# A change to a kernel

A Trainium2 kernel in raw Bass. Each change is traced through the code before it is run; then its result is given, and at the end why.

## The inputs

The reference program's inputs, by name, type and shape:

~~~text
L0_attn_x: float32 [1, 2048, 128]
L0_attn_W_in: float32 [2564, 128]
L0_attn_dw_weight: float32 [256, 4]
L0_attn_dw_bias: float32 [256]
L0_attn_W_out: float32 [128, 256]
L0_attn_skip: float32 [256]
L0_attn_dt_bias: float32 [4]
L0_attn_theta_raw: float32 [4, 128]
L0_attn_k_raw: float32 [4, 128]
L0_ffn_router_w: float32 [128, 8]
L0_ffn_router_b: float32 [8]
L0_ffn_sw1: float32 [128, 256]
L0_ffn_sb1: float32 [256]
L0_ffn_sw2: float32 [256, 128]
L0_ffn_sb2: float32 [128]
L0_ffn_rw1: float32 [8, 128, 256]
L0_ffn_rb1: float32 [8, 256]
L0_ffn_rw2: float32 [8, 256, 128]
L0_ffn_rb2: float32 [8, 128]
~~~

## The kernel

This version passes the check below. Parts that the changes do not touch are left out, as marked.

~~~python
from contextlib import ExitStack
import concourse.bass as bass
from concourse import mybir
F32 = mybir.dt.float32
ALU = mybir.AluOpType
ACT = mybir.ActivationFunctionType
AX = mybir.AxisListType
T, DM = 2048, 128
NH, HD, NS = 4, 64, 128
DI = NH * HD
TAPS = 4
NE, NX, HF = 8, 9, 256
TS = 128
GT = 4
NT, NG = T // TS, T // (TS * GT)
KP = GT * NH
GC = GT * TS
# ... lines 18 to 32 left out
UNITS = tuple((g, 0, GT) for g in range(NG - 1)) + ((NG - 1, 0, GT // 2), (NG - 1, GT // 2, GT))
EARLY, LAST = NG - 1, NG
# ... lines 35 to 43 left out
A_STATS, A_XN, A_XNT, A_ROUTER, A_WEIGHTS, A_ADDS = KP - 2, KP - 1, KP, KP + 1, KP + 3, KP + 4
# ... lines 45 to 49 left out
(F_STATS, F_XN, F_XNT, F_LOGITS, F_EXP, F_LOG1P, F_ROWS, F_BCAST, F_LOG, F_SCAN, F_CENTRE) = (
# ... lines 51 to 58 left out
def build(nc, x, w_inT, dw_wT, dw_bT, w_outT, skipT_in, dt_bias, theta_rawT, k_rawT,
          router_w, router_b, sw1, sb1T, sw2, sb2, rw1, rb1T, rw2, rb2, out):
    ctx = ExitStack()
    with ctx:
        def sb(name, *shape, dtype=F32):
            return ctx.enter_context(nc.sbuf_tensor(name, list(shape), dtype))
        def sem(name):
            return ctx.enter_context(nc.semaphore(name))
        winT = sb("winT", DM, 2 * DI + NH + 4 * NH * NS)
        taps = sb("taps", DM, TAPS, DI)
        biasu = sb("biasu", 128, 2)
        woT = sb("woT", 128, 2, DM)
        skipT = sb("skipT", 128, 2)
        dtbb = sb("dtbb", 128, NH)
        theta = sb("theta", NS, NH)
        avec = sb("avec", NS, NH)
        kvec = sb("kvec", NS, NH)
        sgt = sb("sgt", NS, 4 * NH)
        rw = sb("rw", DM, NE)
        rb = sb("rb", 128, NE)
        w1 = sb("w1", DM, NX, HF)
        b1 = sb("b1", 128, NX, 2)
        w2 = sb("w2", 128, NX, 2, DM)
        b2 = sb("b2", NX, DM)
        ident = sb("ident", 128, 128)
        before = sb("before", 128, NE, NE)
        causal = sb("causal", TS, TS)
        ones = sb("ones", 128, 1)
        keep = sb("keep", NS, KP * MID)
        eps_l2 = sb("eps_l2", 128, 1)
        mhalf = sb("mhalf", 128, 8)
        xr = [sb(f"xr{i}", 128, GT, DM) for i in range(3)]
        xn = sb("xn", 128, GT, DM)
        xnTs = [sb(f"xnT{i}", DM, HALO + GC) for i in range(2)]
# ... lines 93 to 98 stand in the diff
        ab = sb("ab", NS, 2 * PC)
        DTN = 1
        szT = sb("szT", 128, 2, GC)
        uT = sb("uT", 128, 2, GC)
        us = sb("us", 128, GT, DI)
        pr = sb("pr", NS, 4 * PC)
        hist = sb("hist", NS, RING * ST)
        start = sb("start", NS, ST)
        tp = sb("tp", NS, 2 * ST)
        tf = [sb(f"tf{i}", 128, GT * NE * NE) for i in range(2)]
        dtr = tf[1][0:KP, 0:TS]
        lraw, lx, le, lp0, lp1 = (tf[0][:, i * KP:(i + 1) * KP] for i in range(5))
        lp = [lp0, lp1]
        sqs = sb("sqs", NS, 2 * 4 * TS)
        squares = lambda t, i: t[:, i * 4 * TS:(i + 1) * 4 * TS].rearrange("p (j t) -> p j t", j=4)
        sq = [squares(sqs, 0), squares(sqs, 1), squares(hist, 0), squares(hist, 1), squares(hist, 2)]
        NSQ = len(sq)
        mm = [sb(f"mm{i}", NS, 4, 2, TS) for i in range(2)]
        big = sb("big", 128, 16 * 2 * TS)
        part = lambda i: big[:, i * 2 * TS:(i + 1) * 2 * TS].rearrange("p (i t) -> p i t", i=2)
        wt = [part(i) for i in range(8)]
        vt = [sb(f"vt{i}", NS, 2, TS) for i in range(2)]
        vts = [part(8 + i) for i in range(8)]
        gtm = sb("gtm", TS, 8 * TS)
        gts = [gtm[:, i * TS:(i + 1) * TS] for i in range(8)]
        rrow = sb("rrow", 128, 2, TS)
        nsq = sb("nsq", 128, 2, NH)
        rinv = sb("rinv", 128, 2, NH)
# ... lines 127 to 140 left out
        xnT2 = sb("xnT2", DM, GC)
# ... lines 142 to 159 left out
        RR = bank("RR")
# ... lines 161 to 167 left out
        ln_var, ln_rstd, ln_xn = sem("ln_var"), sem("ln_rstd"), sem("ln_xn")
        h_ready, h_free = sem("h_ready"), sem("h_free")
# ... lines 170 to 181 left out
        r_done, tail_done, rts_done, rt_done, z_done, y1_done, op_done, x2_done, xi_done = (sem(s) for s in
            ("r_done", "tail_done", "rts_done", "rt_done", "z_done", "y1_done", "op_done", "x2_done",
# ... lines 184 to 187 left out
        def coef2(f, kind, second):
            slot = MID + 1 + second if f else MID - second
            return view(ab, kind * PC + slot, (SL, KP), (2 if f else -2, DS))
        c1 = lambda f, second: coef2(f, 1 - f, second)
# ... lines 192 to 197 left out
        def fill_part(fill_op, scratch, i0, n, part):
            row = lambda f, comp, out: view(pr, comp * 2 * PC + (MID + 2 * i0 + out if f else MID - 2 * i0 - out),
                                            (SL, 2 * KP), (2 if f else -2, n))
            coef = lambda f, kind: view(ab, kind * PC + (MID + 1 + 2 * i0 if f else MID - 2 * i0),
# ... lines 202 to 206 left out
            if what == 1:
                fill_op(row(f, f, 1), row(f, f, 0), tmp(f), ALU.subtract)
# ... lines 209 to 216 left out
        LN1, LN2 = 0, 1
        def ln_index(kind, g):
            if kind == LN1:
                return max(2 * g - 1, 0)
            return 2 * g + 2 if g < NG - 1 else NG + g
        acc_before = lambda u, e: NX * (GT * UNITS[u][0] + UNITS[u][1]) + e * (UNITS[u][2] - UNITS[u][1])
        whole = lambda u: u < EARLY
        banks_of = lambda u: GV if u == EARLY else YY
        hh_of = lambda u, n: hh[n % 2] if whole(u) else hh_half[n % 2]
        USE = {}
        def plan(*name):
            USE[name] = len(USE)
        def plan_early(g, k):
            if k == F_XNT:
                plan("xnT", g)
# ... lines 232 to 242 left out
        for g in range(NG):
            for k in range(MID_STEPS):
# ... lines 245 to 255 left out
                else:
                    if k == A_XNT:
                        plan("xnT2", EARLY)
                    if k == A_ROUTER:
                        plan("router", EARLY)
                    if k >= A_ROUTER:
                        plan("hidden", EARLY, k - A_ROUTER)
            if g + 1 < NG:
                plan("u", g + 1, 1)
                plan("z", g + 1, 1)
                plan("xnT2", g)
# ... lines 267 to 273 left out
        for e in range(A_IN_LOOP, NE):
            plan("hidden", EARLY, e)
        plan("xnT2", LAST)
        plan("w9T", EARLY)
        plan("hidden", EARLY, NE)
        plan("router", LAST)
        for e in range(NX):
            if e == NE:
                plan("w9T", LAST)
            plan("hidden", LAST, e)
        h_read_of = lambda *name: USE[name] + 1
        @block.sync
        def _(sp):
            xv = x.rearrange("o (g c t) d -> (o g) t c d", g=NG, c=GT)
            ov = out.rearrange("o (g c t) d -> (o g) t c d", g=NG, c=GT)
            def dma_x(g):
                if g >= 3:
                    sp.wait_ge(st_out, 16 * (g - 2))
                sp.dma_start(xr[g % 3][:], xv[g]).then_inc(ld_x[g], 16)
# ... lines 293 to 316 left out
            for u, (g, c0, c1) in enumerate(UNITS):
                sp.wait_ge(acc, acc_before(u, NX))
                sp.dma_start(ov[g][:, c0:c1], xr[g % 3][:, c0:c1]).then_inc(st_out, 16)
                if g + 3 < NG:
                    dma_x(g + 3)
            sp.wait_ge(st_out, 16 * len(UNITS))
        LD_S, LD_U, LD_W, LD_F = 3 * 16, 2 * 16, 4 * 16, 11 * 16
        @block.tensor
        def _(pe):
            uses = [0]
            def h_bank(*name):
                n = USE[name]
# ... lines 329 to 333 left out
            def norm_T(kind, g):
                pe.wait_ge(ln_xn, ln_index(kind, g) + 1)
                hb = h_bank("xnT" if kind == LN1 else "xnT2", g)
                for c in range(*(UNITS[g][1:] if kind == LN2 else (0, GT))):
                    last = pe.transpose(hb[:, c * TS:(c + 1) * TS], xn[:, c, :], ident[:])
                last.then_inc(h_ready, 1)
            def front_early(g, k):
                if k == F_XNT:
                    norm_T(LN1, g)
                if k == F_LOGITS:
                    pe.wait_ge(h_free, h_read_of("xnT", g))
                    hb = h_bank("logits", g)
                    for c in range(GT):
                        last = pe.matmul(hb[:, NH * c:NH * c + NH],
                                         xnTs[g % 2][:, HALO + c * TS:HALO + (c + 1) * TS],
                                         winT[:, COL_DT:COL_DT + NH], start=True, stop=True)
                    last.then_inc(h_ready, 1)
                if k == F_ROWS:
                    pe.wait_ge(dt_done, g + 1)
                    hb = h_bank("rows", g)
                    pe.transpose(hb[0:KP, 0:TS], dtts[g % 2][:], ident[:]).then_inc(h_ready, 1)
                if 0 <= k - F_BCAST < NH:
                    h = k - F_BCAST
                    pe.wait_ge(h_free, h_read_of("rows", g))
                    hb = h_bank("bcast", g, h)
                    for c in range(GT):
                        row = NH * c + h
                        last = pe.matmul(hb[:, c * TS:(c + 1) * TS], ident[0:KP, row:row + 1].broadcast_to([KP, 128]),
                                         dtr, start=True, stop=True)
                    last.then_inc(h_ready, 1)
            def front_late(g, what, i):
# ... lines 365 to 385 left out
                last.then_inc(h_ready, 1)
            def router(u):
                pe.wait_ge(h_free, h_read_of("xnT2", u))
                hb = h_bank("router", u)
                for c in range(*UNITS[u][1:]):
                    last = pe.matmul(hb[:, NE * c:NE * c + NE], xnT2[:, c * TS:(c + 1) * TS], rw[:],
                                     start=True, stop=True)
                last.then_inc(h_ready, 1)
            def router_T(u):
                pe.wait_ge(w9_done, u + 1)
                hb = h_bank("w9T", u)
                for c in range(*UNITS[u][1:]):
                    last = pe.transpose(hb[0:NX, c * TS:(c + 1) * TS], w9[:, c, :], ident[:])
                last.then_inc(h_ready, 1)
            def hidden(u, e):
                if whole(u):
                    for i in range(2):
                        hb = h_bank("hidden", u, e, i)
                        pe.matmul(hb[:], w1[:, e, i * 128:(i + 1) * 128], xnT2[:], start=True, stop=True)\
                            .then_inc(h_ready, 1)
                else:
                    hb = h_bank("hidden", u, e)
                    if e == 0:
                        pe.wait_ge(h_free, h_read_of("xnT2", u))
                    cols = slice(UNITS[u][1] * TS, UNITS[u][2] * TS)
                    for i in range(2):
                        last = pe.matmul(hb[:, i * 2 * TS:(i + 1) * 2 * TS], w1[:, e, i * 128:(i + 1) * 128],
                                         xnT2[:, cols], start=True, stop=True)
                    last.then_inc(h_ready, 1)
            def expert_out(u, e):
                pe.wait_ge(h_free, h_read_of("hidden", u, e, 1) if whole(u) else h_read_of("hidden", u, e))
# ... lines 417 to 422 stand in the diff
                    pe.wait_ge(gm_done, NT * NH)
                    pe.wait_ge(vt_done, NT * NH)
                yb = banks_of(u)[n % 2]
                for c in range(c0, c1):
                    to = slice((c - c0) * TS, (c - c0 + 1) * TS)
                    for i in range(2):
                        last = pe.matmul(yb[:, to], h[:, i, to], w2[:, e, i, :],
                                         start=(i == 0), stop=(i == 1 and e != NE))
                    if e == NE:
                        last = pe.matmul(yb[:, to], w9T[:, c * TS:(c + 1) * TS], b2[:], start=False, stop=True)
                last.then_inc(y_ready, 1)
            def proj(q):
                g, k = divmod(q, KP)
                c, h = divmod(k, NH)
                if q >= 2:
                    pe.wait_ge(mul_done, q - 1)
                b = BC[q % 2]
                xt = xnTs[g % 2][:, HALO + c * TS:HALO + (c + 1) * TS]
                for j in range(4):
                    col = COL_BC + h * 4 * NS + (0, 2, 1, 3)[j] * NS
                    last = pe.matmul(b[:, j * TS:(j + 1) * TS], winT[:, col:col + NS], xt, start=True, stop=True)
                last.then_inc(bc_ready, 1)
            def sums(tile):
                q = NH * tile
                hb = h_bank("sums", tile)
                pe.wait_ge(sq_done, q + NH)
                for i in range(2):
# ... lines 450 to 452 left out
                last.then_inc(h_ready, 1)
# ... lines 454 to 464 left out
            def norms_back(tile):
# ... lines 466 to 469 left out
                last.then_inc(h_ready, 1)
            def norms_C(tile):
# ... lines 472 to 476 left out
                last.then_inc(h_ready, 1)
            def tail(tile):
                pe.wait_ge(ub_done, tile + 1)
                pe.wait_ge(vt_done, NH * (tile + 1))
                if tile:
                    pe.wait_ge(z_done, tile)
# ... lines 483 to 524 left out
            for k in range(MID_STEPS):
                front_early(0, k)
# ... lines 527 to 533 left out
            for g in range(NG):
                for k in range(MID_STEPS):
# ... lines 536 to 553 left out
                    if g + 1 < NG:
                        front_early(g + 1, k)
# ... lines 556 to 558 left out
                    else:
                        if k == A_XNT:
                            norm_T(LN2, EARLY)
                        if k == A_ROUTER:
                            router(EARLY)
                        if k >= A_ROUTER:
                            hidden(EARLY, k - A_ROUTER)
                        if k > A_ROUTER:
                            expert_out(EARLY, k - A_ROUTER - 1)
                if g + 1 < NG:
                    front_late(g + 1, "u", 1)
                    front_late(g + 1, "z", 1)
                    norm_T(LN2, g)
# ... lines 572 to 575 left out
                            router_T(g)
                        hidden(g, e)
                        if e:
                            expert_out(g, e - 1)
                    expert_out(g, NE)
            for e in range(A_IN_LOOP, NE):
                hidden(EARLY, e)
                expert_out(EARLY, e - 1)
            norm_T(LN2, LAST)
            router_T(EARLY)
            hidden(EARLY, NE)
            expert_out(EARLY, NE - 1)
            router(LAST)
            hidden(LAST, 0)
            expert_out(EARLY, NE)
            for e in range(1, NX):
                if e == NE:
                    router_T(LAST)
                hidden(LAST, e)
                expert_out(LAST, e - 1)
            expert_out(LAST, NE)
        @block.scalar
        def _(act):
            uses = [0]
            def h_read(*name):
                n = USE[name]
                assert n == uses[0]
                uses[0] += 1
# ... lines 604 to 609 stand in the diff
                    xt = xnTs[g % 2]
                    if g:
                        act.wait_ge(h_free, h_read_of("xnT", g - 1))
                        act.activation(xt[:, 0:HALO], xnTs[(g - 1) % 2][:, GC:GC + HALO], ACT.Copy)
                    act.activation(xt[:, HALO:HALO + GC], hb[:], ACT.Copy).then_inc(h_free, 1)
                if k == F_LOGITS:
                    hb = h_read("logits", g)
                    act.activation(lraw, hb[:, 0:KP], ACT.Copy).then_inc(h_free, 1)
                if k == F_EXP:
                    act.wait_ge(dt_e, g + 1)
                    act.activation(le, lx, ACT.Exp).then_inc(dt_exp, 1)
                if k == F_ROWS:
                    hb = h_read("rows", g)
                    act.activation(dtr, hb[0:KP, 0:TS], ACT.Copy).then_inc(h_free, 1)
                if 0 <= k - F_BCAST < NH:
                    h = k - F_BCAST
                    hb = h_read("bcast", g, h)
                    if h == 0 and g:
                        act.wait_ge(de_done, g)
                        act.wait_ge(fill, FILL_OPS * g)
                    act.activation(den_of(h), hb[:].rearrange("p (c f t) -> p c f t", c=GT, f=2), ACT.Identity,
                                   bias=kvec[:, h:h + 1], scale=avec[:, h:h + 1])
                    act.activation(view(ab, DTN + h * SL, (NH * SL, GT), (1, TS)), by_tile(hb[:]), ACT.Copy)\
                        .then_inc(h_free, 1)
                if k == F_LOG:
                    act.wait_ge(den_done, NH * (g + 1))
                    act.activation(lden[:], lden[:], ACT.Ln, bias=1.0).then_inc(ln_den, 1)
            def inverse_den(g):
# ... lines 638 to 640 left out
                act.activation(powers(PC), logs, ACT.Exp, scale=-1.0).then_inc(inv_den, 1)
            def running_den(g):
                act.activation(powers(0), logs, ACT.Exp).then_inc(de_done, 1)
            def front_late(g, what, i):
# ... lines 645 to 648 left out
                if what == "u":
                    if g:
                        act.wait_ge(op_done, before)
                    for j in range(2):
                        last = act.activation(uT[:, j, tiles], by_half(hb)[:, j, :], ACT.Silu, bias=biasu[:, j:j + 1])
# ... lines 654 to 673 left out
            def pair(q):
# ... lines 675 to 678 left out
                if q >= NSQ:
                    act.wait_ge(h_ready, h_read_of("sums", (q - NSQ) // NH))
# ... lines 681 to 695 left out
            def norms_copy(tile):
# ... lines 697 to 699 left out
                act.activation(nsq[:], view(hb, 0, (TS, 2), (32, NH)), ACT.Identity, bias=eps_l2[:]).then_inc(h_free, 1)
# ... lines 701 to 712 left out
            def norm2(u):
                hb = h_read("xnT2", u)
                g, c0, c1 = UNITS[u]
                if 0 < u < LAST:
                    act.wait_ge(y_ready, NX * u)
                act.activation(xnT2[:, c0 * TS:c1 * TS], hb[:, c0 * TS:c1 * TS], ACT.Copy).then_inc(h_free, 1)
            def router_read(u):
                hb = h_read("router", u)
                g, c0, c1 = UNITS[u]
                act.activation(lg[:, c0:c1], hb[:, c0 * NE:c1 * NE].rearrange("p (c e) -> p c e", e=NE), ACT.Copy)\
                    .then_inc(h_free, 1)
            def router_exp(u):
                g, c0, c1 = UNITS[u]
                act.wait_ge(lg_c, u + 1)
                act.activation(el[:, c0:c1], ls[:, c0:c1], ACT.Exp).then_inc(el_done, 1)
            def router_T(u):
                hb = h_read("w9T", u)
                cols = slice(UNITS[u][1] * TS, UNITS[u][2] * TS)
                act.activation(w9T[:, cols], hb[0:NX, cols], ACT.Copy).then_inc(h_free, 1)
            def gelus(u, e):
                n = u * NX + e
                h = hh_of(u, n)
                hb = h_read("hidden", u, e, 0) if whole(u) else h_read("hidden", u, e)
                if n >= 2:
                    act.wait_ge(y_ready, n - 1)
                if whole(u):
                    act.activation(h[:, 0, :], hb[:], ACT.Gelu, bias=b1[:, e, 0:1]).then_inc(h_free, 1)
                    hb = h_read("hidden", u, e, 1)
                    act.activation(h[:, 1, :], hb[:], ACT.Gelu, bias=b1[:, e, 1:2]).then_inc(h_free, 1)
                else:
                    for i in range(2):
                        last = act.activation(h[:, i, :], hb[:, i * 2 * TS:(i + 1) * 2 * TS], ACT.Gelu,
                                              bias=b1[:, e, i:i + 1])
# ... lines 746 to 751 stand in the diff
                front_early(0, k)
            inverse_den(0)
            running_den(0)
            act.wait_ge(ld_w, LD_W)
            for i in range(2):
                for what in ("u", "z", "us"):
                    front_late(0, what, i)
            for n in range(CHUNKS):
                convert(0, n)
            for g in range(NG):
                for k in range(MID_STEPS):
                    if k < KP:
                        pair(KP * g + k)
                    if 0 <= k - COPIES < KP:
                        vt_copy(KP * g + k - COPIES)
                    for tile in due(g, k - 1, NORMS):
                        norms_copy(tile)
                    for tile in due(g, k - 1, NORMS_C):
                        norms_C_copy(tile)
                    for tile in due(g, k - 1, SUMS):
                        sums_copy(tile)
# ... lines 773 to 783 stand in the diff
                            router_read(EARLY)
                            router_exp(EARLY)
                        if k - 1 >= A_ROUTER:
                            gelus(EARLY, k - 1 - A_ROUTER)
                    if g + 1 < NG:
                        if k == F_INV:
                            inverse_den(g + 1)
                        if k == F_DEN:
                            running_den(g + 1)
# ... lines 793 to 798 stand in the diff
                    for e in range(NX):
                        if e == NE:
                            router_T(g)
                        gelus(g, e)
                        if e == 0:
                            router_exp(g)
                        for n, last in CONV_AFTER:
                            if e == last:
# ... lines 807 to 812 stand in the diff
            router_read(LAST)
            for e in range(NX):
                if e == NE:
                    router_T(LAST)
                gelus(LAST, e)
                if e == 0:
                    router_exp(LAST)
        @block.vector
        def _(dve):
            chain = [0]
            def link(ins):
                chain[0] += 1
                ins.then_inc(dve_chain, 1)
                dve.wait_ge(dve_chain, chain[0])
            def norm_stats(kind, u):
                g, c0, c1 = UNITS[u] if kind == LN2 else (u, 0, GT)
                xg = xr[g % 3]
                if kind == LN1:
                    dve.wait_ge(ld_x[g], 16)
# ... lines 832 to 861 stand in the diff
                                           lraw.rearrange("p (c h) -> p c h", c=GT),
                                           view(dtbb, 0, (0, GT), (1, NH)), ALU.add))
                    dve.tensor_scalar(lx, lx, 0.0, None, ALU.min).then_inc(dt_e, 1)
                if k == F_LOG1P:
                    dve.wait_ge(dt_exp, g + 1)
                    link(dve.tensor_scalar(le, le, E_MAX, None, ALU.min))
                    link(dve.tensor_scalar(lp[0], le, 1.0 / 9, None, ALU.mult))
                    for i, m in enumerate(range(8, 0, -1)):
                        c = (1.0 if m % 2 else -1.0) / m
                        link(dve.scalar_tensor_tensor(out=lp[(i + 1) % 2], in0=lp[i % 2], scalar=c, in1=le,
                                                      op0=ALU.add, op1=ALU.mult))
                    if g >= 2:
                        dve.wait_ge(ub_done, GT * (g - 1))
                    dve.tensor_scalar(dtts[g % 2][:], lp[0], DT_MIN, DT_MAX, ALU.max, ALU.min).then_inc(dt_done, 1)
                if 1 <= k - F_BCAST < 1 + NH:
                    h = k - F_BCAST - 1
                    dve.wait_ge(h_free, h_read_of("bcast", g, h))
                    dve.tensor_tensor(den_of(h), den_of(h), view(ab, DTN + h * SL, (NH * SL, GT), (MID, 2), (1, MID)),
                                      ALU.mult).then_inc(den_done, 1)
                if 0 <= k - F_SCAN < F_CENTRE - F_SCAN:
                    dve.wait_ge(ln_den, g + 1)
                    f = k - F_SCAN
                    run = view(lden, KP * MID if f else KP * MID - 1, (1 if f else -1, KP * MID))
                    dve.tensor_tensor_scan(run, keep[:], run, 0.0, ALU.mult, ALU.add if f else ALU.subtract)\
                        .then_inc(lcum, 1)
            def beta(g):
                dve.wait_ge(inv_den, g + 1)
# ... lines 889 to 914 left out
            def matrices(g, part):
                def after(n):
                    dve.wait_ge(mat_d, MAT_OPS * g + n)
                if part == 0:
                    dve.wait_ge(ab_done, g + 1)
                    if g:
                        dve.wait_ge(wv_done, KP * g)
                        dve.wait_ge(h_ready, h_read_of("sums", GT * g - 1))
                    for f in range(2):
                        dve.tensor_tensor(scr(f, 0), c1(f, 0), c2(f, 0), ALU.mult).then_inc(mat_d, 1)
                    dve.tensor_tensor(scr_x(1), c1(1, 1), c2(1, 0), ALU.mult).then_inc(mat_d, 1)
                if part == 1:
# ... lines 927 to 931 left out
                    for f in range(2):
                        after(4 + f)
                        dve.tensor_tensor(scr(f, 0), c1(f, 1), scr(f, 1), ALU.mult).then_inc(mat_d, 1)
                    after(6)
                    dve.tensor_tensor(scr_x(1), c2(1, 1), entry(1, "x", "x"), ALU.mult).then_inc(mat_d, 1)
                if part == 2:
                    for f in range(2):
                        after(7 + f)
                        dve.scalar_tensor_tensor(out=entry(f, "x", "v"), in0=scr(f, 0), scalar=-1.0, in1=c1(f, 0),
                                                 op0=ALU.mult, op1=ALU.subtract).then_inc(mat_d, 1)
# ... lines 942 to 997 left out
            def state_sum(tile):
# ... lines 999 to 1001 left out
                dve.tensor_tensor(zz[:], xi[tile % 2][:], RR[:].rearrange("p (i d) -> p i d", i=2), ALU.add)\
                    .then_inc(z_done, 1)
            def state(tile):
                k = NH * (tile % GT)
                dve.wait_ge(tr_done, tile // GT + 1)
                dve.wait_ge(z_done, tile)
# ... lines 1008 to 1021 left out
            def residual(tile):
                dve.wait_ge(op_done, tile + 1)
                xg = xr[(tile // GT) % 3][:, tile % GT, :]
                dve.tensor_tensor(xg, OO[:, 2 * TS:2 * TS + DM], xg, ALU.add).then_inc(x2_done, 1)
                g, c = divmod(tile, GT)
                if c and (g, c) != UNITS[LAST][:2]:
                    dve.wait_ge(x2_done, tile)
                    dve.bn_stats(stats[:, c - 1, :], xr[(tile // GT) % 3][:, c - 1, :])
            def router_max(u):
                g, c0, c1 = UNITS[u]
                at, n = slice(c0, c1), c1 - c0
                dve.wait_ge(h_free, h_read_of("router", u))
                link(dve.tensor_tensor(lg[:, at], lg[:, at], view(rb, 0, (0, n), (1, NE)), ALU.add))
                link(dve.tensor_reduce(lm[:, at], lg[:, at], AX.X, ALU.max))
                dve.tensor_tensor(ls[:, at], lg[:, at], view(lm, c0, (1, n), (0, NE)), ALU.subtract).then_inc(lg_c, 1)
            def router_stage(u, stage):
                g, c0, c1 = UNITS[u]
                at, n = slice(c0, c1), c1 - c0
                if stage:
                    dve.wait_ge(router_d, (ROUTER_STAGES - 1) * u + stage)
                lj = view(lg, c0 * NE, (NE, n), (0, NE), (1, NE))
                li = view(lg, c0 * NE, (NE, n), (1, NE), (0, NE))
# ... lines 1044 to 1062 left out
                if stage == 7:
                    if 0 < u < LAST:
                        dve.wait_ge(acc, acc_before(u, 0))
                    dve.memset(w9[:, at, NE:NX], 1.0)
                    dve.tensor_tensor(w9[:, at, 0:NE], selw[:, at], view(einv, c0, (1, n), (0, NE)), ALU.mult)\
                        .then_inc(w9_done, 1)
            def add_expert(u, e, c):
                g, c0, c1 = UNITS[u]
                n = u * NX + e
                if c == c0:
                    dve.wait_ge(y_ready, n + 1)
                if e == 0 and c == c0:
                    dve.wait_ge(w9_done, u + 1)
                yb = banks_of(u)[n % 2]
                if e:
                    dve.wait_ge(acc, acc_before(u, e - 1) + c - c0 + 1)
                xg = xr[g % 3][:, c, :]
                dve.scalar_tensor_tensor(out=xg, in0=yb[:, (c - c0) * TS:(c - c0 + 1) * TS], scalar=w9[:, c, e:e + 1],
                                         in1=xg, op0=ALU.mult, op1=ALU.add).then_inc(acc, 1)
            def add_half(u, e):
                for c in range(*UNITS[u][1:]):
                    add_expert(u, e, c)
            def between(g, slot):
                if g and slot < ROUTER_STAGES:
                    router_stage(g - 1, slot)
                if slot == SKIP_SLOT:
                    skip_gate(g)
                e, c = divmod(slot - EXPERT_SLOT, EXPERT_SLOTS)
                if g and 0 <= e < NX and c < GT:
                    add_expert(g - 1, e, c)
                n, late = divmod(slot - FILL_SLOT, EXPERT_SLOTS)
                if 0 <= n < 4 and late < 2:
                    if n == 0 and late == 0:
                        dve.wait_ge(conv, CHUNKS * g + FILLS[0][1] // CHUNK)
                    fill_part(fill_op, mm, *FILLS[0], 2 * n + late)
            dve.memset(ones[:], 1.0)
            dve.memset(mhalf[:], -0.5)
            dve.memset(eps_l2[:], EPS_L2)
            dve.memset(xnTs[0][:, 0:HALO], 0.0)
            identity_states()
            dve.memset(view(de, MID, (SL, 2 * KP), (1, 1)), 1.0)
            dve.memset(keep[:], 1.0).then_inc(cst, 1)
            dve.wait_ge(cst, 1)
            dve.memset(view(keep, 0, (MID, KP), (1, 1)), 0.0).then_inc(cst, 1)
            dve.wait_ge(cst, 2)
            front_early(0, F_STATS)
            dve.wait_ge(prep_a, 1)
            link(dve.tensor_scalar(sgt[:, 2 * NH:], sgt[:, 2 * NH:], 1.0, None, ALU.add))
            link(dve.reciprocal(sgt[:, 2 * NH:], sgt[:, 2 * NH:]))
            dve.tensor_scalar(kvec[:], sgt[:, 3 * NH:], K_MAX, None, ALU.mult)
# ... lines 1113 to 1119 stand in the diff
            last.then_inc(taps_done, 1)
            for k in range(F_XNT, MID_STEPS):
                front_early(0, k)
            beta(0)
            alpha(0)
            for part in range(3):
                matrices(0, part)
            for g in range(NG):
                for i in range(DS):
                    step_products(i)
                    between(g, 2 * i)
                    step_sums(g, i)
                    between(g, 2 * i + 1)
                for i0, n in FILLS[1:]:
                    dve.wait_ge(conv, CHUNKS * g + (i0 + n) // CHUNK)
                    for part in range(8):
                        fill_part(fill_op, mm, i0, n, part)
                dve.wait_ge(fill, FILL_OPS * (g + 1))
                for k in range(MID_STEPS):
                    for tile in due(g, k, STATE_SUM):
                        if tile % GT < GT - 1:
                            state_sum(tile)
                    if k < KP:
                        pair(KP * g + k)
                    for tile in due(g, k, OUT):
                        residual(tile)
                    for tile in due(g, k, TILE_OUT):
                        tile_out(tile)
                    if k < KP:
                        products(KP * g + k)
                    if 0 <= k - MASK < KP:
                        causal_g(KP * g + k - MASK)
                    for tile in due(g, k, STATE):
                        if tile:
                            state(tile)
                    if g + 1 < NG:
                        front_early(g + 1, k)
                        if k == F_BETA:
                            beta(g + 1)
                        if k == F_ALPHA:
                            alpha(g + 1)
                    else:
# ... lines 1162 to 1169 stand in the diff
                            for stage in range(ROUTER_STAGES):
                                router_stage(EARLY, stage)
                        if k == B_STATS:
                            dve.wait_ge(x2_done, NT)
                            norm_stats(LN2, LAST)
                        if k >= A_ADDS:
                            add_half(EARLY, k - A_ADDS)
                if g + 1 < NG:
                    dve.wait_ge(x2_done, GT * (g + 1))
# ... lines 1179 to 1189 stand in the diff
            for stage in range(4):
                router_stage(LAST, stage)
            for e in range(NE - 1, NX):
                add_half(EARLY, e)
            for stage in range(4, ROUTER_STAGES):
                router_stage(LAST, stage)
            for e in range(NX):
                add_half(LAST, e)
        @block.gpsimd
        def _(pool):
            chain = [0]
            def link(ins):
                chain[0] += 1
                ins.then_inc(pool_chain, 1)
                pool.wait_ge(pool_chain, chain[0])
            def rstd_of(n, c0=0, c1=GT):
# ... lines 1206 to 1212 stand in the diff
                if g:
                    link(pool.tensor_copy(edge[:, :, 0:NH], edge[:, :, KP:KP + NH]))
                pool.tensor_copy(edge[:, 0:2, NH:], view(p, TS, (SL, 2), (2 * SL, KP)))
                link(pool.tensor_tensor(edge[:, 2:4, NH:], view(p, W0 + TS, (SL, 2), (2 * SL, KP)),
                                        view(d, PC + TS, (0, 2), (SL, KP)), ALU.mult))
                link(pool.tensor_tensor(ew[:], edge[:, 2:4, 0:KP], view(d, 0, (0, 2), (SL, KP)), ALU.mult))
                first = lambda o: view(p, o, (0, 2), (2 * SL, KP))
                y = edge[:, 0:2, 0:KP]
                pool.tensor_tensor(tra[:, 0], first(W0 + SL), y, ALU.mult)
                pool.tensor_tensor(tra[:, 1], first(SL), ew[:], ALU.mult)
                pool.tensor_tensor(tra[:, 2], first(0), ew[:], ALU.mult)
                link(pool.tensor_tensor(tra[:, 3], first(W0), y, ALU.mult))
                pool.tensor_tensor(tr[:, :, 0, :], tra[:, 0], tra[:, 1], ALU.subtract)
                pool.tensor_tensor(tr[:, :, 1, :], tra[:, 2], tra[:, 3], ALU.subtract).then_inc(tr_done, 1)
            def wv(q):
                pool.wait_ge(mul_done, q + 1)
                if q >= 8:
                    pool.wait_ge(tail_done, (q - 8) // NH + 1)
                m = mm[q % 2]
                pool.tensor_tensor(wt[q % 8][:], m[:, 0], m[:, 3], ALU.add)
                if q >= 2:
                    pool.wait_ge(gv_done, q - 1)
                pool.tensor_tensor(vt[q % 2][:], view(m, 5 * TS, (-3 * TS, 2), (1, TS)),
                                   view(m, 3 * TS, (TS, 2), (1, TS)), ALU.subtract).then_inc(wv_done, 1)
            def matrices(g):
                pool.wait_ge(ab_done, g + 1)
                if g:
                    pool.wait_ge(h_ready, h_read_of("sums", GT * g - 1))
                link(pool.tensor_tensor(scr_x(0), c1(0, 1), c2(0, 0), ALU.mult))
                link(pool.tensor_scalar(entry(0, "x", "x"), scr_x(0), -1.0, 1.0, ALU.mult, ALU.add))
                link(pool.tensor_tensor(scr_x(0), c2(0, 1), entry(0, "x", "x"), ALU.mult))
                pool.tensor_tensor(entry(0, "v", "x"), c2(0, 0), scr_x(0), ALU.add).then_inc(mat_p, 1)
            def ubar(tile):
                g, c = divmod(tile, GT)
                pool.wait_ge(h_free, h_read_of("norms", tile))
                pool.tensor_tensor(rinv[:].rearrange("p i h -> p (i h)"), nsq[:].rearrange("p i h -> p (i h)"),
                                   mhalf[:], ALU.pow).then_inc(inv_done, 1)
                pool.wait_ge(inv_done, tile + 1)
                link(pool.tensor_tensor(du[:], rinv[:, 0, :], dtts[g % 2][:, NH * c:NH * c + NH], ALU.mult))
# ... lines 1252 to 1267 left out
            link(pool.memset(before[:], 1.0))
# ... lines 1269 to 1272 left out
            link(pool.affine_select(out=before[:], in_=before[:], compare_op=ALU.is_gt, fill=0.0, base=0,
# ... lines 1274 to 1278 left out
            for g in range(NG):
                for k in range(MID_STEPS):
# ... lines 1281 to 1286 left out
                    if g == NG - 1 and k == A_XN:
                        rstd_of(ln_index(LN2, EARLY), *UNITS[EARLY][1:])
                    if k < KP:
                        wv(KP * g + k)
                    if g + 1 < NG and k == F_STATS:
                        rstd_of(ln_index(LN1, g + 1))
                if g + 1 < NG:
                    matrices(g + 1)
                    rstd_of(ln_index(LN2, g))
            rstd_of(ln_index(LN2, LAST), *UNITS[LAST][1:])
def kernel(**inputs):
# ... lines 1298 to 1313 left out
    for name, v in laid.items():
        v = np.ascontiguousarray(v)
        arrays[f"in_{name}"] = v
        args[name] = nc.dram_tensor(f"in_{name}", v.shape, mybir.dt.from_np(v.dtype), kind="ExternalInput").ap()
    args["out"] = nc.dram_tensor("out_0", (1, T, DM), F32, kind="ExternalOutput").ap()
# ... lines 1319 to 1321 left out
~~~

## The check

Each version is built for the chip and then run in the instruction-level simulator with its race detector on. The run must end, and the outputs must be finite and agree with the reference within bounds. A version can fail by a data race, a semaphore race, a deadlock, NaN or inf, wrong values, a read of memory that it has not written, or a refusal by the build. The simulator fills memory that was never written with NaN and refuses most reads of bytes that still belong to an earlier tile.

## Change 1, to the kernel above

~~~diff
--- before.py
+++ after.py
@@ -93,6 +93,8 @@
         stats = sb("stats", 128, GT, 6)
         mv = sb("mv", 128, GT, 2)
         rstd = sb("rstd", 128, GT)
+        shift = sb("shift", 128, GT)
+        nmean = sb("nmean", 128, GT)
         dtts = [sb(f"dtt{i}", 128, KP) for i in range(2)]
         lden = sb("lden", NS, 2 * KP * MID)
         de = sb("de", NS, 2 * PC)
@@ -417,6 +419,8 @@
                 g, c0, c1 = UNITS[u]
                 n = u * NX + e
                 h = hh_of(u, n)
+                if whole(u) and e == 0:
+                    pe.wait_ge(z_done, GT * (u + 1))
                 if e >= 2:
                     pe.wait_ge(acc, acc_before(u, e - 1))
                 elif u == EARLY:
@@ -604,6 +608,20 @@
                 act.wait_ge(h_ready, n + 1)
                 return HB[n % 2]
             by_tile = lambda t: t.rearrange("p (c t) -> p c t", c=GT)
+            def norm_apply(kind, u):
+                g, c0, c1 = UNITS[u] if kind == LN2 else (u, 0, GT)
+                n = ln_index(kind, u)
+                act.wait_ge(ln_rstd, n + 1)
+                if kind == LN2:
+                    last = ("xnT", u + 1) if whole(u) else ("xnT2", u - 1)
+                else:
+                    last = ("xnT2", g - 2) if g >= 2 else ("xnT", g - 1)
+                if n:
+                    act.wait_ge(h_ready, USE[last] + 1)
+                for c in range(c0, c1):
+                    last = act.activation(xn[:, c, :], xr[g % 3][:, c, :], ACT.Identity, bias=shift[:, c:c + 1],
+                                          scale=rstd[:, c:c + 1])
+                last.then_inc(ln_xn, 1)
             def front_early(g, k):
                 if k == F_XNT:
                     hb = h_read("xnT", g)
@@ -746,6 +764,7 @@
                     last.then_inc(h_free, 1)
             act.wait_ge(ld_s, LD_S)
             act.activation(sgt[:, 2 * NH:4 * NH], sgt[:, 0:2 * NH], ACT.Exp, scale=-1.0).then_inc(prep_a, 1)
+            norm_apply(LN1, 0)
             act.wait_ge(cst_g, 1)
             act.wait_ge(prep, 1)
             for k in range(MID_STEPS):
@@ -773,11 +792,15 @@
                     for tile in due(g, k - 1, TAIL):
                         rts_copy(tile)
                     if g + 1 < NG:
+                        if k == F_XN:
+                            norm_apply(LN1, g + 1)
                         front_early(g + 1, k - 1)
                         for what, at in (("u", L_U), ("z", L_Z), ("us", L_US)):
                             if k - 1 == at:
                                 front_late(g + 1, what, 0)
                     else:
+                        if k == A_XN:
+                            norm_apply(LN2, EARLY)
                         if k - 1 == A_XNT:
                             norm2(EARLY)
                         if k - 1 == A_ROUTER:
@@ -793,6 +816,7 @@
                 if g + 1 < NG:
                     front_late(g + 1, "u", 1)
                     front_late(g + 1, "z", 1)
+                    norm_apply(LN2, g)
                     norm2(g)
                     router_read(g)
                     front_late(g + 1, "us", 1)
@@ -807,6 +831,7 @@
                                 convert(g + 1, n)
             for e in range(A_IN_LOOP - 1, NE):
                 gelus(EARLY, e)
+            norm_apply(LN2, LAST)
             norm2(LAST)
             router_T(EARLY)
             gelus(EARLY, NE)
@@ -832,30 +857,16 @@
                 for c in range(GT) if kind == LN1 else (c1 - 1,):
                     last = dve.bn_stats(stats[:, c, :], xg[:, c, :])
                 link(last)
+                if ln_index(kind, u):
+                    dve.wait_ge(ln_rstd, ln_index(kind, u))
                 for c in range(c0, c1):
                     last = dve.bn_aggr(mv[:, c, :], stats[:, c, :])
                 link(last)
+                dve.tensor_scalar(nmean[:, c0:c1], mv[:, c0:c1, 0], -1.0, None, ALU.mult)
                 dve.tensor_scalar(mv[:, c0:c1, 1], mv[:, c0:c1, 1], EPS_LN, None, ALU.add).then_inc(ln_var, 1)
-            def norm_apply(kind, u):
-                g, c0, c1 = UNITS[u] if kind == LN2 else (u, 0, GT)
-                xg = xr[g % 3]
-                n = ln_index(kind, u)
-                dve.wait_ge(ln_rstd, n + 1)
-                if kind == LN2:
-                    last = ("xnT", u + 1) if whole(u) else ("xnT2", u - 1)
-                else:
-                    last = ("xnT2", g - 2) if g >= 2 else ("xnT", g - 1)
-                if n:
-                    dve.wait_ge(h_ready, USE[last] + 1)
-                for c in range(c0, c1):
-                    last = dve.tensor_scalar(xn[:, c, :], xg[:, c, :], mv[:, c, 0:1], rstd[:, c:c + 1],
-                                             ALU.subtract, ALU.mult)
-                last.then_inc(ln_xn, 1)
             def front_early(g, k):
                 if k == F_STATS:
                     norm_stats(LN1, g)
-                if k == F_XN:
-                    norm_apply(LN1, g)
                 if k == F_EXP:
                     dve.wait_ge(h_free, h_read_of("logits", g))
                     link(dve.tensor_tensor(lx.rearrange("p (c h) -> p c h", c=GT),
@@ -1113,7 +1124,6 @@
             link(dve.tensor_scalar(theta[:], sgt[:, 2 * NH:3 * NH], PI, None, ALU.mult))
             dve.tensor_tensor(avec[:], theta[:], theta[:], ALU.mult).then_inc(prep, 1)
             dve.wait_ge(prep, 1)
-            front_early(0, F_XN)
             dve.wait_ge(ld_u, LD_U)
             for k in range(TAPS):
                 last = dve.tensor_tensor(taps[:, k, :], taps[:, k, :], winT[:, COL_U:COL_U + DI], ALU.mult)
@@ -1162,8 +1172,6 @@
                         if k == A_STATS:
                             dve.wait_ge(x2_done, GT * g + GT // 2)
                             norm_stats(LN2, EARLY)
-                        if k == A_XN:
-                            norm_apply(LN2, EARLY)
                         if k == A_ROUTER + 1:
                             router_max(EARLY)
                         if k == A_WEIGHTS:
@@ -1179,11 +1187,9 @@
                     norm_stats(LN2, g)
                     state_sum(GT * (g + 1) - 1)
                     matrices(g + 1, 0)
-                    norm_apply(LN2, g)
                     matrices(g + 1, 1)
                     router_max(g)
                     matrices(g + 1, 2)
-            norm_apply(LN2, LAST)
             for e in range(MID_STEPS - A_ADDS, NE - 1):
                 add_half(EARLY, e)
             router_max(LAST)
@@ -1206,7 +1212,8 @@
                 pool.wait_ge(ln_var, n + 1)
                 if n:
                     pool.wait_ge(ln_xn, n)
-                pool.tensor_tensor(rstd[:, c0:c1], mv[:, c0:c1, 1], mhalf[:, c0:c1], ALU.pow).then_inc(ln_rstd, 1)
+                link(pool.tensor_tensor(rstd[:, c0:c1], mv[:, c0:c1, 1], mhalf[:, c0:c1], ALU.pow))
+                pool.tensor_tensor(shift[:, c0:c1], nmean[:, c0:c1], rstd[:, c0:c1], ALU.mult).then_inc(ln_rstd, 1)
             def crossings(g):
                 p, d = pr, de
                 W0 = 2 * PC
~~~

### Trace

1. The hunks in order.
- SBUF gains `shift` and `nmean`, each [128, 4] F32.
- PE `expert_out` gains `z_done >= GT*(u+1)` for whole units at e == 0.
- ACT gains `norm_apply`: it waits on `ln_rstd` and `h_ready`, reads `xr`, `shift` and `rstd`, writes `xn` and increments `ln_xn`.
- ACT calls it after `prep_a`, at k == F_XN, at k == A_XN, before `norm2(g)` and before `norm2(LAST)`.
- DVE `norm_stats` gains an `ln_rstd` wait and a write of `nmean`.
- DVE loses `norm_apply` and all its calls, with their `ln_rstd` and `h_ready` waits.
- Pool `rstd_of` links the pow, then multiplies `nmean` by `rstd` into `shift`, and that multiply now carries `ln_rstd`.

2. Arithmetic and operands. The old form is (x - mean) * rstd. The new one is func(scale*in + bias) with scale rstd and bias -mean*rstd, which is the same value up to rounding. ACT already takes [128,1] operands in `bias=kvec[:, h:h + 1], scale=avec[:, h:h + 1]`. `xr` and `xn` are SBUF. `nmean`, `rstd` and `shift` are SBUF too, so Pool touches no PSUM. Growth is 32 data bytes per partition.

3. LN numbering with NG = 2048/512 = 4. `ln_index` gives LN1(0)=0, LN1(1)=1, LN2(0)=2, LN1(2)=3, LN2(1)=4, LN1(3)=5, LN2(2)=6, EARLY=4+3=7, LAST=8. ACT calls them as LN1(0); group 0: LN1(1), LN2(0); group 1: LN1(2), LN2(1); group 2: LN1(3), LN2(2); group 3: EARLY, then LAST. That is 0 to 8 in order, so PE's `ln_xn >= n+1` selects the matching apply.

4. Is `nmean` complete when Pool reads it? DVE links `bn_aggr`, issues the `nmean` op, then the epsilon op with `.then_inc(ln_var, 1)`. The Trainium skill (VectorE and PSUM pages) gives DVE a strict FIFO and a pipe that empties between ops, but warns that a dependent same-engine read still needs a semaphore. The epsilon op does not read `nmean`; it works on mv column 1, while `nmean` reads column 0. The consumer is Pool behind the later op's completion increment, and the earlier op in the FIFO has drained by then.

5. Can DVE overwrite `mv` or `nmean` while Pool reads the previous values? Before `bn_aggr` for n, `dve.wait_ge(ln_rstd, n)` needs n increments. The increment for n-1 sits on the `shift` multiply, after the linked pow. Pool's reads of `mv` and `nmean` are therefore finished: n=1 needs 1, n=4 needs 4, n=8 needs 8. DVE and ACT both read `ln_rstd` with values only Pool raises, one at a time. The new wait settles this reuse.

6. `rstd` and `shift`. Pool's pow is linked before the multiply reads `rstd`, a required fence across cores. Pool writes for n only after `ln_xn >= n`; that count comes from ACT's last activation of apply n-1, and ACT is FIFO. ACT waits for n+1 before reading. Both directions are ordered.

7. `xn` reuse against PE transposes. LN1(1) waits on use ("xnT",0). LN2(0) waits on ("xnT",1), LN1(2) on ("xnT2",0), LN2(1) on ("xnT",2). EARLY waits on ("xnT2",2) and LAST on ("xnT2",3). Each is the immediately preceding LN's transpose, and `h_ready >= USE+1` is its completion. For LN1(0) the guard `if n:` skips the absent name.

8. `xr` is now read by ACT but written by DVE. Reading after the DMA: `ld_x` is met by DVE in `norm_stats`, then `ln_var`, then `ln_rstd`. For LN2, DVE waits `x2_done` first. Could `add_expert(u,0,c)` overwrite `xr` under ACT's read? It waits `y_ready >= n+1`, from `expert_out(u,0)`, which needs the hidden read, the `xnT2` copy, the transposes and `ln_xn`. For group 3, EARLY reads c 0..1 while `residual` writes c 2..3; LAST reads c 2..3 while `add_half(EARLY)` writes c 0..1. Residual on the same tile after LN1 depends on projections of `xnT`, hence on `ln_xn`. The store and reload follow `acc`, later still. No unordered pair appears.

9. Removed ordering toward PE. DVE used to issue `state_sum(GT*(g+1)-1)` before `norm_apply(LN2, g)`, so `ln_xn` also implied that `RR` had been read. Now PE can transpose earlier. Could expert output hit `RR` while DVE reads it? The layout of `YY` is left out, but `pe.wait_ge(z_done, GT*(u+1))` stands before the first output: 4, 8, 12 for u=0,1,2, exactly the state sums through that group. Expert e=1 follows on the same PE queue. The `OO` reads are before `x2_done`, hence before the stats. EARLY keeps its `gm_done` and `vt_done` waits.

10. Removed ordering toward DVE and ACT. `matrices(g+1,0)` has explicit `wv_done` and `h_ready` waits, and parts 1 and 2 have `after(...)`. For group 0 the three parts already ran with no apply between. Lines 927-931 are left out. ACT's `convert(g+1, n)` follows `router_exp(g)` in program order, which waits `lg_c` from `router_max(g)`, after matrices part 1. `router_read` overwrites `lg` only after `ln_var` of that unit, behind DVE's earlier router stages.

11. Deadlock at the start. DVE issues `front_early(0, F_STATS)` before waiting `prep_a`; ACT raises `prep_a` before its apply. Pool's startup `rstd_of` is in the left-out lines; formerly DVE waited for the same increment before the front could proceed.

12. Deadlock in groups 0 to 2. At k == F_XN ACT has issued `pair`, `vt_copy` and the due(g, k-1) copies. It needs DVE's and Pool's F_STATS step, an earlier step, and a transpose PE issued before this group. At the group end ACT waits on DVE's `norm_stats` and on Pool's `matrices(g+1)`, which wait on `ab_done` and old `sums`. DVE's `norm_stats` wait needs `ln_rstd` 2g+2, already raised inside the loop. PE's new `z_done` wait is weaker than the old block at `norm_T`.

13. EARLY: A_STATS = 14, A_XN = 15. ACT at 15 has done copies due at 14, then waits for Pool's step 15 `rstd_of`. Pool's step 15 begins with left-out lines 1281-1286, perhaps including `ubar`, which waits for ACT's `norms_copy`. If such a call needed a copy due at 15, which ACT issues only at 16, there would be a cycle. The offsets are not printed, so this stays an open risk without evidence. Pool's `wv(15)` comes after the rstd, so it is not in the chain.

14. LAST. ACT waits after `gelus(EARLY, NE-1)`. DVE's stats at B_STATS precede the tail, with wait 8 met by EARLY. Pool's final `rstd_of` needs `ln_var` 9 and `ln_xn` 8. PE issues `hidden(EARLY, NE-1)` before blocking on `ln_xn` 9, so ACT's gelu inputs exist. No cycle.

15. Weighing. No race, illegal operand or wrong formula follows from the printed lines. The riskiest new access is ACT's read of `xr` beside DVE's expert adds, closed by `dve.wait_ge(y_ready, n + 1)`; reuse of `nmean` is closed by `dve.wait_ge(ln_rstd, ln_index(kind, u))`. The remaining doubt is a cycle at A_XN through unprinted Pool lines. The forecast is that the version passes.

Verdict before the run: it passes the check (chance of passing: 80 in 100).

### Result

The version passed the check. It also gave the right result on a Trainium2 chip.

## Why change 1 passed

A near version failed with a data race:

~~~text
PsumBankConflict: PSUM bank conflict (core 0): PE WRITE(RR) and the earlier DVE READ(RR) both use PSUM bank 4, partitions 0-31, and nothing orders them: the earlier instruction is DVE instruction #293 and engine PE is only synchronized with DVE instructions through #292.
Prior Instruction I-4350 : DVE TensorTensor wait:S[xi_done]>=4 out=[dt.float32@zz_set:[[512, 128], [1, 512]]] in=[dt.float32@xi1_set:[[512, 128], [1, 512]], dt.float32@RR_set:[[512, 128], [1, 512]]] op=AluOpType.add  update:S[z_done]++1
[cut]
~~~

From that version to this one:

~~~diff
--- before.py
+++ after.py
@@ -420,4 +420,6 @@
                 n = u * NX + e
                 h = hh_of(u, n)
+                if whole(u) and e == 0:
+                    pe.wait_ge(z_done, GT * (u + 1))
                 if e >= 2:
                     pe.wait_ge(acc, acc_before(u, e - 1))
~~~

The weak point is PSUM bank `RR` at a group's end. DVE issues `norm_stats(LN2, g)`, then `state_sum(GT * (g + 1) - 1)`, which reads `RR` and increments `z_done`. Formerly DVE's own `norm_apply(LN2, g)` came after that read, so PE's wait on `ln_xn` also covered it. With the apply on ACT, `ln_xn` follows only from `ln_var`, Pool's `ln_rstd` and ACT, and `ln_var` is raised before the read.

The near version lacked only PE's wait. Its message names the unordered DVE read of `RR` with `xi_done>=4` (likely tile 3) and a PE write to bank 4; PE was ordered only through DVE #292, likely the op that raises `ln_var`. The writer is likely the first `expert_out`, since `banks_of` gives `YY`, whose contents are left out.

`pe.wait_ge(z_done, GT * (u + 1))` requires 4, 8 and 12 for units 0, 1 and 2, each group's last state sum. Later experts follow on the same PE queue. The rule comes from the message and from the Trainium skill's PSUM page: two engines on one bank and quadrant must be ordered. Reuse of `mv` and `nmean` is held by DVE's new wait `dve.wait_ge(ln_rstd, ln_index(kind, u))`.

The trace in hindsight. Step 9 decided it: it found the lost order between `RR`'s read and PE's output, and closed it with the `z_done` wait at 4, 8 and 12.

Step 6 is false in "across cores": the pow and the multiply cover the same 128 partitions from partition 0, so each Q7 core reads only what it wrote itself, and the skill's rule concerns a different core's partitions.

Step 13's doubt, a cycle at `A_XN` through left-out Pool lines, is settled by the clean run. Steps 9, 10 and 11 leaned in part on left-out lines (`YY`, part of `matrices`, Pool's start), and step 12 on the unprinted `F_STATS` preceding `F_XN`.

To carry over. When an operation moves to another engine and its completion semaphore moves too, list what the old engine had issued before it, such as a PSUM read, and check that each consumer of that semaphore which reuses the bank is still ordered after that read, through the new chain of semaphores or by a wait of its own.
